# A change to a kernel

A Trainium2 kernel in raw Bass. Each change is traced through the code before it is run; then its result is given, and at the end why.

## The inputs

The reference program's inputs, by name, type and shape:

~~~text
L0_attn_values: float32 [8, 256, 128]
L0_attn_input_weights: float32 [128, 128]
L0_attn_output_weight: float32 [128, 128]
L0_ffn_centroids: float32 [8, 128]
L0_ffn_ln_g: float32 [8, 128]
L0_ffn_ln_b: float32 [8, 128]
L0_ffn_W1: float32 [8, 128, 512]
L0_ffn_b1: float32 [8, 512]
L0_ffn_W2: float32 [8, 512, 128]
L0_ffn_b2: float32 [8, 128]
~~~

## The kernel

This version passes the check below.

~~~python
import concourse.bass as bass
from concourse import mybir
from contextlib import ExitStack
ATTN_STD = (1.0, 2.0, 4.0, 8.0)
ATTN_OFFSET = (-1.0, -2.0, -4.0, -8.0)
def attention_moe_block(nc, x_d, wi_d, wo_d, cent_d, lng_d, lnb_d, w1_d, b1_d, w2_d, b2_d, toep_d, out_d):
    fp32, bf16, f16, i32 = mybir.dt.float32, mybir.dt.bfloat16, mybir.dt.float16, mybir.dt.int32
    u32 = mybir.dt.uint32
    ALU, ACT, AX = mybir.AluOpType, mybir.ActivationFunctionType, mybir.AxisListType
    P = 128
    B, L, D = x_d.shape
    E, _, F = w1_d.shape
    T = B * L
    NT = T // P
    FB = F // P
    CAP = NT + E - 1
    NG = len(ATTN_STD)
    HD = D // (2 * NG)
    HALF = NT // 2
    NB = HALF // 2
    EPS = 1e-5
    S = 64.0
    ROW = D + 4
    CE = D + E
    NR = 2 * E + FB * E
    REGION = T + P
    SPARE = CAP - NT
    NOWHERE = 2 * T
    GT = 4
    rows_dram = nc.dram_tensor("expert_rows", [E * REGION + SPARE * P, ROW], fp32, kind="Internal").ap()
    b2_dram = nc.dram_tensor("b2_parts", [3, E, D], bf16, kind="Internal").ap()
    x_view = x_d.rearrange("b l d -> (b l) d").rearrange("(t p) d -> p t d", p=P)
    out_rows = out_d.rearrange("b l d -> (b l) d")
    ctx = ExitStack()
    with ctx:
        def sb(name, shape, dt=fp32):
            return ctx.enter_context(nc.sbuf_tensor(name, shape, dt))
        def sem(name):
            return ctx.enter_context(nc.semaphore(name))
        bank = [ctx.enter_context(nc.psum_tensor(f"bank{i}", [P, 512], fp32)) for i in range(8)]
        ident = sb("ident", [P, P])
        ones_bf = sb("ones_bf", [P, P], bf16)
        before = sb("before", [P, P], bf16)
        tile_no = sb("tile_no", [1, CAP])
        tile_thr = sb("tile_thr", [P, NT])
        first_wt = sb("first_wt", [P, E])
        region0 = sb("region0", [P, E])
        pad = sb("pad", [P, SPARE, ROW])
        ones_e = sb("ones_e", [P, E])
        eps_t = sb("eps_t", [P, 4])
        cent = sb("cent", [E, D])
        small = sb("small", [NR, D])
        smallT = sb("smallT", [P, NR])
        centring = sb("centring", [P, CE])
        wi = sb("wi", [P, D])
        wo = sb("wo", [P, D])
        wxc = sb("wxc", [P, CE])
        woc = sb("woc", [P, CE])
        toep = sb("toep", [P, NG, 3 * P])
        w1 = sb("w1", [P, E, F])
        w1s = sb("w1s", [P, E * F])
        w1p = w1s[:, :].bitcast(f16).rearrange("p (e f k c) -> p e f k c", e=E, f=FB, k=2)
        w2 = sb("w2", [P, E * FB * D])
        b1s = sb("b1s", [P, E * FB])
        b2 = sb("b2", [E, D])
        b2r = sb("b2r", [E, 2, D])
        b2e = sb("b2e", [E, 3, D], bf16)
        b2p = sb("b2p", [3, 2 * E * F], bf16)
        ones3 = sb("ones3", [3, P], bf16)
        gS = sb("gS", [P, E])
        x = sb("x", [P, NT, D])
        xT = sb("xT", [P, NT, P])
        v = sb("v", [P, NT, D])
        xc = sb("xc", [P, NT, E])
        att = sb("att", [P, 4, NB, D])
        attT = sb("attT", [P, 4, NB, P])
        st1 = sb("st1", [P, NT, 6])
        mv1 = sb("mv1", [P, NT, 2])
        rs1 = sb("rs1", [P, NT])
        sq_junk = sb("sq_junk", [P, D])
        sq_junk2 = sb("sq_junk2", [P, D])
        ssq2 = sb("ssq2", [P, NT])
        ssq = sb("ssq", [P, NT])
        rso = sb("rso", [P, NT])
        x1 = sb("x1", [P, NT, ROW])
        ocr = sb("ocr", [P, NT, E])
        lg = sb("lg", [P, NT, E])
        colsum = sb("colsum", [P, 1])
        csum = sb("csum", [E, 1])
        mx = sb("mx", [P, NT])
        key = sb("key", [P, NT, E])
        hot = sb("hot", [P, 4, 2 * GT + 1, E], bf16)
        base = sb("base", [P, 5, E])
        posf = sb("posf", [P, NT, E])
        pos = sb("pos", [P, NT], i32)
        free_i = sb("free_i", [1, E], i32)
        count = sb("count", [1, E])
        cmpt = sb("cmpt", [1, E, NT])
        ntile = sb("ntile", [1, E])
        tend = sb("tend", [1, E])
        skip = sb("skip", [1, E])
        past = sb("past", [1, CAP, E])
        jump = sb("jump", [1, CAP, E])
        ef = sb("ef", [1, CAP])
        rf = sb("rf", [1, CAP])
        etab = sb("etab", [1, CAP], i32)
        rtab = sb("rtab", [1, CAP], i32)
        xg = sb("xg", [P, CAP, ROW])
        xn = sb("xn", [P, 3, D])
        xh = sb("xh", [P, 2, P], f16)
        xl = sb("xl", [P, 2, P], f16)
        h = sb("h", [P, 3, FB, P])
        z = sb("z", [P, 2, D])
        st3 = sb("st3", [P, 2, 6])
        mv3 = sb("mv3", [P, 2, 2])
        sd3 = sb("sd3", [P, 2])
        rs3 = sb("rs3", [P, 2])
        nm3 = sb("nm3", [P, 2])
        zn = sb("zn", [P, 2, D])
        o = sb("o", [P, CAP, D])
        l_cent, l_small, l_wi, l_wo, l_toep = sem("l_cent"), sem("l_small"), sem("l_wi"), sem("l_wo"), sem("l_toep")
        l_x = [sem(f"l_x{q}") for q in range(4)]
        l_w1 = [sem(f"l_w1{q}") for q in range(2)]
        l_w2, l_b2 = sem("l_w2"), sem("l_b2")
        c_pool, c_dve, c_pad, p_b2, s_b2, l_b2p = (sem("c_pool"), sem("c_dve"), sem("c_pad"), sem("p_b2"), sem("s_b2"),
                                                   sem("l_b2p"))
        p_cent, p_wi, p_T, p_w, p_wo, p_woc, p_smallT = (sem("p_cent"), sem("p_wi"), sem("p_T"), sem("p_w"), sem("p_wo"),
                                                        sem("p_woc"), sem("p_smallT"))
        p_gS, p_w1h, p_w1l, p_b1, p_b1s = (sem("p_gS"), sem("p_w1h"), sem("p_w1l"),
                                                  sem("p_b1"), sem("p_b1s"))
        a_mean, a_st, a_var, a_sd, a_rs = sem("a_mean"), sem("a_st"), sem("a_var"), sem("a_sd"), sem("a_rs")
        a_T, a_Te, a_v, a_ve, a_c, a_ce = (sem("a_T"), sem("a_Te"), sem("a_v"), sem("a_ve"), sem("a_c"), sem("a_ce"))
        a_o, a_sq, a_osd, a_ors, a_x1, a_oc, a_oe = (sem("a_o"), sem("a_sq"), sem("a_osd"), sem("a_ors"),
                                                     sem("a_x1"), sem("a_oc"), sem("a_oe"))
        a_var2, a_sd2, a_row, a_lg = sem("a_var2"), sem("a_sd2"), sem("a_row"), sem("a_lg")
        s_rows, s_pad = sem("s_rows"), sem("s_pad")
        r_key, r_place, r_dve, r_hot, r_rank, r_pos, r_free, r_tab = (sem("r_key"), sem("r_place"), sem("r_dve"), sem("r_hot"), sem("r_rank"), sem("r_pos"),
                                                     sem("r_free"), sem("r_tab"))
        g_x = [sem(f"g_x{i}") for i in range(2)]
        s_out = sem("s_out")
        e_xn, e_xT, e_xh, e_xl, e_h1a, e_h1b, e_ha, e_hb = (
            sem("e_xn"), sem("e_xT"), sem("e_xh"), sem("e_xl"), sem("e_h1a"), sem("e_h1b"),
            sem("e_ha"), sem("e_hb"))
        e_nm = sem("e_nm")
        e_y, e_z, e_st, e_var, e_sd, e_rs, e_zn, e_o = (sem("e_y"), sem("e_z"), sem("e_st"), sem("e_var"),
                                                       sem("e_sd"), sem("e_rs"), sem("e_zn"), sem("e_o"))
        bT = [bank[0], bank[1]]
        bV = [bank[2], bank[3]]
        bC = [bank[4], bank[5]]
        bO = [bank[6], bank[7], bank[2], bank[3]]
        def pair(b):
            return b[:, 0:2 * CE].rearrange("p (t c) -> p t c", c=CE)
        rank = bank[0][:, 0:(GT + 1) * E].rearrange("p (t e) -> p t e", e=E)
        b1_ps = bank[4][:, 0:E * FB]
        psX = [bank[0], bank[1]]
        psHa = [bank[2], bank[3]]
        psHb = [bank[4], bank[5]]
        psY = [bank[6], bank[7]]
        def otiles(n):
            hf, qb, bp = n // 4, (n // 2) % 2, n % 2
            t0 = HALF * hf + qb + 4 * bp
            return t0, t0 + 2
        def gtiles(gr):
            t0 = HALF * (gr // 2) + gr % 2
            return slice(t0, t0 + 7, 2)
        def table_values(table, engine, largest):
            return nc.values_load_multi_w_load_instructions(
                table[0:1, :], engines=(engine,), min_val=0, max_val=largest,
                skip_runtime_bounds_check_because="sums of counts of at most T tokens, cut at the last expert")[1]
        def of_expert(weights, width, offset, first, size):
            last = 4 * (E - 1) * width + first + size
            return weights[:, :].bitcast(mybir.dt.uint8)[:, first:last][:, bass.ds(offset, size)]
        def pad_experts(queue, experts):
            queue.wait_ge(c_pad, 2)
            queue.wait_ge(r_free, 1)
            for e in experts:
                row = queue.value_load(free_i[0:1, e:e + 1], min_val=e * REGION, max_val=e * REGION + T)
                queue.dma_start(rows_dram[bass.ds(row, P), :], pad[:, 0, :]).then_inc(s_pad, 16)
        block = ctx.enter_context(nc.Block())
        @block.sync
        def _(sp):
            def load_x(q):
                sp.dma_start(x[:, 4 * q:4 * q + 4, :], x_view[:, 4 * q:4 * q + 4, :]).then_inc(l_x[q], 16)
            load_x(0)
            sp.dma_start(wi[:, :], wi_d).then_inc(l_wi, 16)
            load_x(1)
            sp.dma_start(toep[:, :, :], toep_d.rearrange("p (g c) -> p g c", g=NG)).then_inc(l_toep, 16)
            load_x(2)
            sp.dma_start(small[0:E, :], lng_d).then_inc(l_small, 16)
            sp.dma_start(small[E:2 * E, :], lnb_d).then_inc(l_small, 16)
            sp.dma_start(small[2 * E:NR, :], b1_d.rearrange("e (f p) -> (e f) p", p=P)).then_inc(l_small, 16)
            load_x(3)
            sp.dma_start(b2[:, :], b2_d).then_inc(l_b2, 16)
            for q in range(2):
                sp.dma_start(w1[:, 4 * q:4 * q + 4, :], w1_d[4 * q:4 * q + 4].rearrange("e d f -> d e f"))\
                    .then_inc(l_w1[q], 16)
            sp.dma_start(w2[:, :].rearrange("p (e f d) -> p e f d", e=E, f=FB),
                         w2_d.rearrange("e (f p) d -> p e f d", p=P)).then_inc(l_w2, 16)
            sp.wait_ge(p_b2, 5)
            sp.dma_start(b2_dram.rearrange("k e d -> e k d"), b2e[:, :, :]).then_inc(s_b2, 16)
            sp.wait_ge(s_b2, 16)
            sp.dma_start(b2p[:, :].rearrange("k (e c) -> k e c", e=E)[:, :, 0:D], b2_dram).then_inc(l_b2p, 16)
            sp.wait_ge(c_pad, 2)
            sp.dma_start(rows_dram[E * REGION:E * REGION + SPARE * P, :].rearrange("(s p) c -> p s c", p=P),
                         pad[:, :, :]).then_inc(s_pad, 16)
            pad_experts(sp, range(0, E // 2))
            sp.wait_ge(r_tab, 2)
            first_row = table_values(rtab, mybir.EngineType.SP, E * REGION + SPARE * P - P)
            sp.wait_ge(s_rows, 16 * NT)
            sp.wait_ge(s_pad, 16 * (E + 1))
            for j in range(CAP):
                if j >= 2:
                    sp.wait_ge(g_x[j % 2], 16 * (j // 2))
                sp.dma_start(xg[:, j, :], rows_dram[bass.ds(first_row[j], P), :]).then_inc(g_x[j % 2], 16)
        @block.gpsimd
        def _(pool):
            g = nc.gpsimd
            g.memset(ident[:, :], 0.0).then_inc(c_pool, 1)
            g.memset(before[:, :], 1.0).then_inc(c_pool, 1)
            pool.wait_ge(c_pool, 2)
            g.affine_select(out=ident[:, :], in_=ident[:, :], compare_op=ALU.not_equal, fill=1.0, base=0,
                            pattern=[[-1, P]], channel_multiplier=1).then_inc(c_pool, 1)
            g.affine_select(out=before[:, :], in_=before[:, :], compare_op=ALU.is_gt, fill=0.0, base=0,
                            pattern=[[1, P]], channel_multiplier=-1).then_inc(c_pool, 1)
            g.iota(tile_no[:, :], pattern=[[1, CAP]], base=0, channel_multiplier=0,
                   allow_small_or_imprecise_dtypes=True).then_inc(c_pool, 1)
            g.iota(tile_thr[:, :], pattern=[[P, NT]], base=0, channel_multiplier=0,
                   allow_small_or_imprecise_dtypes=True).then_inc(c_pool, 1)
            g.iota(first_wt[:, :], pattern=[[-1, E]], base=E, channel_multiplier=0,
                   allow_small_or_imprecise_dtypes=True).then_inc(c_pool, 1)
            g.iota(region0[:, :], pattern=[[REGION, E]], base=0, channel_multiplier=0,
                   allow_small_or_imprecise_dtypes=True).then_inc(c_pool, 1)
            g.iota(x1[:, :, ROW - 1].bitcast(i32), pattern=[[P, NT]], base=0, channel_multiplier=1)\
                .then_inc(c_pool, 1)
            g.memset(pad[:, :, 0:ROW - 1], 0.0).then_inc(c_pad, 1)
            g.iota(pad[:, :, ROW - 1].bitcast(i32), pattern=[[0, SPARE]], base=NOWHERE, channel_multiplier=0)\
                .then_inc(c_pad, 1)
            pool.wait_ge(l_b2, 16)
            g.tensor_scalar(b2r[:, 0, :], b2[:, :], S, 1.0, ALU.mult, ALU.mult).then_inc(p_b2, 1)
            pool.wait_ge(p_b2, 1)
            g.tensor_copy(b2e[:, 0, :], b2r[:, 0, :]).then_inc(p_b2, 1)
            pool.wait_ge(p_b2, 2)
            g.tensor_tensor(b2r[:, 1, :], b2r[:, 0, :], b2e[:, 0, :], ALU.subtract).then_inc(p_b2, 1)
            pool.wait_ge(p_b2, 3)
            g.tensor_copy(b2e[:, 1, :], b2r[:, 1, :]).then_inc(p_b2, 1)
            pool.wait_ge(p_b2, 4)
            g.tensor_tensor(b2e[:, 2, :], b2r[:, 1, :], b2e[:, 1, :], ALU.subtract).then_inc(p_b2, 1)
            for gr in range(4):
                pool.wait_ge(a_mean, 4)
                pool.wait_ge(a_row, gr + 1)
                pool.wait_ge(r_pos, gr + 1)
                for k, t in enumerate(range(NT)[gtiles(gr)]):
                    g.indirect_dma_start(
                        out=rows_dram, out_offset=bass.IndirectOffsetOnAxis(
                            ap=pos[:, 4 * gr + k:4 * gr + k + 1].bitcast(u32), axis=0),
                        in_=x1[:, t, :], in_offset=None).then_inc(s_rows, 16)
            for j in range(CAP):
                pool.wait_ge(e_zn, j + 1)
                g.tensor_tensor(o[:, j, :], zn[:, j % 2, :], xg[:, j, 0:D], ALU.add).then_inc(e_o, 1)
                pool.wait_ge(e_o, j + 1)
                g.indirect_dma_start(out=out_rows, out_offset=bass.IndirectOffsetOnAxis(
                                         ap=xg[:, j, ROW - 1:ROW].bitcast(u32), axis=0),
                                     in_=o[:, j, :], in_offset=None, bounds_check=T - 1, oob_is_err=False)\
                    .then_inc(s_out, 16)
            pool.wait_ge(s_out, 16 * CAP)
        @block.scalar
        def _(act):
            s = nc.scalar
            act.dma_start(cent[:, :], cent_d).then_inc(l_cent, 16)
            act.dma_start(wo[:, :], wo_d).then_inc(l_wo, 16)
            act.wait_ge(c_dve, 4)
            s.activation(sq_junk[:, 0:1], eps_t[:, 0:1], ACT.Sqrt, bias=eps_t[:, 0:1])
            def evac_T(n):
                dst = xT[:, 4 * n:4 * n + 4, :] if n < 4 else attT[:, n - 4, :, :]
                act.wait_ge(a_T, n + 1)
                s.activation(dst, bT[n % 2][:, :].rearrange("p (t c) -> p t c", c=P), ACT.Copy).then_inc(a_Te, 1)
            def sd_1(q):
                act.wait_ge(a_var, 4 * q + 4)
                s.activation(rs1[:, 4 * q:4 * q + 4], mv1[:, 4 * q:4 * q + 4, 1], ACT.Sqrt, bias=eps_t[:, 0:1])\
                    .then_inc(a_sd, 1)
            def evac_C(c):
                act.wait_ge(a_c, c + 1)
                s.activation(att[:, c, :, :], bC[c % 2][:, :].rearrange("p (b d) -> p b d", d=D), ACT.Copy)\
                    .then_inc(a_ce, 1)
            def o_stats(n):
                act.wait_ge(a_o, n + 1)
                for k, t in enumerate(otiles(n)):
                    if 2 * n + k:
                        act.wait_ge(a_sq, 2 * n + k)
                    s.activation(sq_junk[:, :], pair(bO[n % 4])[:, k, 0:D], ACT.Square, accum_out=ssq[:, t:t + 1])\
                        .then_inc(a_sq, 1)
                t0, t1 = otiles(n)
                act.wait_ge(a_sq, 2 * n + 2)
                s.activation(rso[:, t0:t1 + 1:2], ssq[:, t0:t1 + 1:2], ACT.Sqrt, bias=eps_t[:, 0:1], scale=1.0 / D)\
                    .then_inc(a_osd, 1)
            def x1_var(n):
                act.wait_ge(a_x1, 2 * n + 2)
                for k, t in enumerate(otiles(n)):
                    if 2 * n + k:
                        act.wait_ge(a_var2, 2 * n + k)
                    s.activation(sq_junk2[:, :], x1[:, t, 0:D], ACT.Square, bias=mv1[:, t, 0:1], scale=-1.0,
                                 accum_out=ssq2[:, t:t + 1]).then_inc(a_var2, 1)
            def sd_2(gr):
                t0 = HALF * (gr // 2) + gr % 2
                act.wait_ge(a_var2, 4 * gr + 4)
                var = ssq2[:, t0:t0 + 7:2]
                s.activation(x1[:, t0:t0 + 7:2, D + 2], var, ACT.Sqrt, bias=eps_t[:, 1:2], scale=1.0 / (D * S ** 2))\
                    .then_inc(a_sd2, 1)
                s.activation(x1[:, t0:t0 + 7:2, D + 1], var, ACT.Sqrt, bias=eps_t[:, 2:3], scale=(1.0 + EPS) / D)\
                    .then_inc(a_sd2, 1)
            def w1_high(e):
                act.wait_ge(l_w1[e // 4], 16)
                act.wait_ge(p_gS, 1)
                s.activation(w1p[:, e, :, 0, :], w1[:, e, :].rearrange("p (f c) -> p f c", f=FB), ACT.Copy, scale=gS[:, e:e + 1])\
                    .then_inc(p_w1h, 1)
            evac_T(0)
            sd_1(0)
            evac_T(1)
            sd_1(1)
            evac_T(2)
            sd_1(2)
            evac_T(3)
            sd_1(3)
            for e in range(2):
                w1_high(e)
            evac_C(0)
            for e in range(2, 4):
                w1_high(e)
            evac_C(1)
            w1_high(4)
            evac_T(4)
            evac_T(5)
            o_stats(0)
            o_stats(1)
            w1_high(5)
            x1_var(0)
            x1_var(1)
            sd_2(0)
            evac_C(2)
            o_stats(2)
            o_stats(3)
            evac_C(3)
            evac_T(6)
            x1_var(2)
            x1_var(3)
            sd_2(1)
            evac_T(7)
            for n in range(4, 8):
                o_stats(n)
                if n in (5, 7):
                    x1_var(n - 1)
                if n == 5:
                    x1_var(5)
                    sd_2(2)
            x1_var(7)
            sd_2(3)
            w1_high(6)
            w1_high(7)
            pad_experts(act, range(E // 2, E))
            def high(j):
                act.wait_ge(e_xT, j + 1)
                if j >= 2:
                    act.wait_ge(e_h1b, j - 1)
                s.activation(xh[:, j % 2, :], psX[j % 2][:, 0:P], ACT.Copy).then_inc(e_xh, 1)
            def hidden_a(j):
                act.wait_ge(e_h1a, j + 1)
                if j >= 3:
                    act.wait_ge(e_y, j - 2)
                for f in range(3):
                    last = s.activation(h[:, j % 3, f, :], psHa[j % 2][:, f * P:(f + 1) * P], ACT.Relu,
                                        bias=b1s[:, bass.ds(expert[j] * FB + f, 1)])
                last.then_inc(e_ha, 1)
            def sd_3(j):
                act.wait_ge(e_var, j + 1)
                s.activation(sd3[:, j % 2:j % 2 + 1], mv3[:, j % 2, 1:2], ACT.Sqrt, bias=eps_t[:, 3:4])\
                    .then_inc(e_sd, 1)
            def normalised(j):
                act.wait_ge(e_nm, j + 1)
                if j >= 2:
                    act.wait_ge(e_o, j - 1)
                s.activation(zn[:, j % 2, :], z[:, j % 2, :], ACT.Identity, scale=rs3[:, j % 2:j % 2 + 1],
                             bias=nm3[:, j % 2:j % 2 + 1]).then_inc(e_zn, 1)
            act.wait_ge(r_tab, 1)
            expert = table_values(etab, mybir.EngineType.Activation, E - 1)
            act.wait_ge(p_b1s, 1)
            high(0)
            for j in range(CAP + 4):
                if 1 <= j <= CAP:
                    hidden_a(j - 1)
                if j + 1 < CAP:
                    high(j + 1)
                if 4 <= j:
                    normalised(j - 4)
                if 3 <= j < CAP + 3:
                    sd_3(j - 3)
        @block.vector
        def _(dve):
            d = nc.vector
            for k, value in enumerate((EPS, EPS / S ** 2, EPS ** 2, EPS * S ** 2)):
                d.memset(eps_t[:, k:k + 1], value).then_inc(c_dve, 1)
            d.memset(ones3[:, :], 1.0).then_inc(c_dve, 1)
            d.memset(ones_bf[:, :], 1.0).then_inc(c_dve, 1)
            d.memset(ones_e[:, :], 1.0).then_inc(c_dve, 1)
            d.memset(hot[:, :, :], 0.0).then_inc(c_dve, 1)
            def x_rstd(q):
                dve.wait_ge(a_sd, q + 1)
                d.reciprocal(rs1[:, 4 * q:4 * q + 4], rs1[:, 4 * q:4 * q + 4]).then_inc(a_rs, 1)
                dve.wait_ge(a_var, 4 * q + 4)
                d.tensor_copy(x1[:, 4 * q:4 * q + 4, D], mv1[:, 4 * q:4 * q + 4, 0]).then_inc(a_mean, 1)
            def x_stat(t):
                if t % 4 == 0:
                    dve.wait_ge(l_x[t // 4], 16)
                d.bn_stats(st1[:, t, :], x[:, t, :]).then_inc(a_st, 1)
            def x_var(q):
                for t in range(4 * q, 4 * q + 4):
                    dve.wait_ge(a_st, t + 1)
                    d.bn_aggr(mv1[:, t, :], st1[:, t, :]).then_inc(a_var, 1)
            dve.wait_ge(l_cent, 16)
            d.reduce_sum(csum[:, :], cent[:, :], AX.X).then_inc(p_cent, 1)
            x_stat(0)
            dve.wait_ge(p_cent, 1)
            d.tensor_scalar(csum[:, :], csum[:, :], -1.0 / D, None, ALU.mult).then_inc(p_cent, 1)
            x_stat(1)
            dve.wait_ge(p_cent, 2)
            d.tensor_scalar(cent[:, :], cent[:, :], csum[:, 0:1], None, ALU.add).then_inc(p_cent, 1)
            dve.wait_ge(l_wi, 16)
            d.reduce_sum(colsum[:, :], wi[:, :], AX.X).then_inc(p_wi, 1)
            x_stat(2)
            dve.wait_ge(p_wi, 1)
            d.tensor_scalar(colsum[:, :], colsum[:, :], -1.0 / D, None, ALU.mult).then_inc(p_wi, 1)
            x_stat(3)
            dve.wait_ge(p_wi, 2)
            d.tensor_scalar(wi[:, :], wi[:, :], colsum[:, 0:1], None, ALU.add).then_inc(p_wi, 1)
            dve.wait_ge(c_pool, 3)
            d.tensor_scalar(centring[:, 0:D], ident[:, :], -1.0 / D, None, ALU.add).then_inc(p_wo, 1)
            dve.wait_ge(p_T, 1)
            d.tensor_copy(wxc[:, D:CE], bank[7][:, 0:E]).then_inc(p_w, 1)
            d.tensor_copy(centring[:, D:CE], bank[7][:, 0:E]).then_inc(p_wo, 1)
            dve.wait_ge(p_T, 2)
            d.tensor_copy(wxc[:, 0:D], bank[6][:, 0:P]).then_inc(p_w, 1)
            def other_parameters():
                dve.wait_ge(p_T, 3)
                d.tensor_copy(woc[:, :], bank[5][:, 0:CE]).then_inc(p_woc, 1)
                dve.wait_ge(p_T, 4)
                d.tensor_copy(smallT[:, :], bank[4][:, 0:NR]).then_inc(p_smallT, 1)
                dve.wait_ge(p_smallT, 1)
                d.tensor_scalar(gS[:, :], smallT[:, 0:E], S, None, ALU.mult).then_inc(p_gS, 1)
            def values(n):
                dve.wait_ge(a_v, n + 1)
                t0 = 2 * n
                if n % 2 == 0:
                    dve.wait_ge(a_rs, n // 2 + 1)
                src = pair(bV[n % 2])
                d.tensor_tensor(v[:, t0:t0 + 2, :], src[:, :, 0:D],
                                rs1[:, t0:t0 + 2].unsqueeze(2).broadcast_to([P, 2, D]), ALU.mult)
                d.tensor_copy(xc[:, t0:t0 + 2, :], src[:, :, D:CE]).then_inc(a_ve, 1)
            def row_rstd(gr):
                t0 = HALF * (gr // 2) + gr % 2
                dve.wait_ge(a_sd2, 2 * gr + 2)
                d.reciprocal(x1[:, t0:t0 + 7:2, D + 1:D + 3], x1[:, t0:t0 + 7:2, D + 1:D + 3]).then_inc(a_row, 1)
            def over_e(a):
                return a.unsqueeze(2).broadcast_to([P, GT, E])
            def over_t(a):
                return a.unsqueeze(1).broadcast_to([P, GT, E])
            def choose(gr, step):
                logit, k, m = lg[:, gtiles(gr), :], key[:, 4 * gr:4 * gr + 4, :], mx[:, 4 * gr:4 * gr + 4]
                if step:
                    dve.wait_ge(r_key, 4 * gr + step)
                if step == 0:
                    dve.wait_ge(a_lg, 2 * gr + 2)
                    d.reduce_max(m, logit, AX.X).then_inc(r_key, 1)
                elif step == 1:
                    d.tensor_tensor(k, logit, over_e(m), ALU.is_equal).then_inc(r_key, 1)
                elif step == 2:
                    d.tensor_tensor(k, k, over_t(first_wt[:, :]), ALU.mult).then_inc(r_key, 1)
                elif step == 3:
                    d.reduce_max(m, k, AX.X).then_inc(r_key, 1)
                else:
                    d.tensor_tensor(hot[:, gr, GT:2 * GT, :], k, over_e(m), ALU.is_equal).then_inc(r_hot, 1)
            def place(gr, step):
                f, m = posf[:, 4 * gr:4 * gr + 4, :], mx[:, 4 * gr:4 * gr + 4]
                if step >= 2:
                    dve.wait_ge(r_place, 4 * gr + step)
                if step == 0:
                    dve.wait_ge(r_rank, gr + 1)
                    if gr:
                        dve.wait_ge(r_place, 4 * gr - 2)
                    d.tensor_tensor(f, rank[:, 0:GT, :], over_t(base[:, gr, :]), ALU.add).then_inc(r_place, 1)
                elif step == 1:
                    d.tensor_tensor(base[:, gr + 1, :], rank[:, GT, :], base[:, gr, :], ALU.add).then_inc(r_place, 1)
                elif step == 2:
                    d.tensor_tensor(f, f, hot[:, gr, GT:2 * GT, :], ALU.mult).then_inc(r_place, 1)
                elif step == 3:
                    d.reduce_sum(m, f, AX.X).then_inc(r_place, 1)
                else:
                    d.tensor_copy(pos[:, 4 * gr:4 * gr + 4], m).then_inc(r_pos, 1)
            def no_route(step):
                pass
            def residual(n, route):
                t0, t1 = otiles(n)
                two = slice(t0, t1 + 1, 2)
                dve.wait_ge(a_osd, n + 1)
                d.reciprocal(rso[:, two], rso[:, two]).then_inc(a_ors, 1)
                route(0)
                dve.wait_ge(a_ors, n + 1)
                src = pair(bO[n % 4])
                route(1)
                d.tensor_tensor(ocr[:, two, :], src[:, :, D:CE], rso[:, two].unsqueeze(2).broadcast_to([P, 2, E]),
                                ALU.mult).then_inc(a_oe, 1)
                for k, t in enumerate((t0, t1)):
                    d.scalar_tensor_tensor(x1[:, t, 0:D], src[:, k, 0:D], rso[:, t:t + 1], x[:, t, :],
                                           ALU.mult, ALU.add).then_inc(a_x1, 1)
                    route(2 + k)
                dve.wait_ge(a_oe, n + 1)
                d.tensor_tensor(lg[:, two, :], ocr[:, two, :], xc[:, two, :], ALU.add).then_inc(a_lg, 1)
                route(4)
            def x_stats(q):
                for t in range(4 * q, 4 * q + 4):
                    x_stat(t)
                x_var(q)
            def w1_low(e):
                dve.wait_ge(p_w1h, e + 1)
                d.scalar_tensor_tensor(w1p[:, e, :, 1, :], w1[:, e, :].rearrange("p (f c) -> p f c", f=FB),
                                       gS[:, e:e + 1], w1p[:, e, :, 0, :], ALU.mult, ALU.subtract).then_inc(p_w1l, 1)
            x_var(0)
            x_stats(1)
            x_rstd(0)
            values(0)
            values(1)
            x_rstd(1)
            values(2)
            values(3)
            other_parameters()
            x_stats(2)
            x_stats(3)
            x_rstd(2)
            x_rstd(3)
            dve.wait_ge(p_gS, 1)
            w1_low(0)
            w1_low(1)
            for n in range(4, 8):
                values(n)
            w1_low(2)
            w1_low(3)
            dve.wait_ge(c_pool, 9)
            dve.wait_ge(c_dve, 8)
            d.tensor_copy(base[:, 0, :], region0[:, :]).then_inc(r_dve, 1)
            dve.wait_ge(r_dve, 1)
            residual(0, no_route)
            residual(1, no_route)
            for step in range(5):
                choose(0, step)
            row_rstd(0)
            for step in range(5):
                place(0, step)
            residual(2, no_route)
            residual(3, no_route)
            for step in range(5):
                choose(1, step)
            row_rstd(1)
            for step in range(5):
                place(1, step)
            residual(4, no_route)
            residual(5, no_route)
            for step in range(5):
                choose(2, step)
            row_rstd(2)
            residual(6, lambda step: place(2, step))
            residual(7, no_route)
            for step in range(5):
                choose(3, step)
            row_rstd(3)
            for step in range(5):
                place(3, step)
            links = [1]
            def link(ins):
                links[0] += 1
                ins.then_inc(r_dve, 1)
                dve.wait_ge(r_dve, links[0])
            d.tensor_copy(free_i[:, :], base[0:1, 4, :]).then_inc(r_free, 1)
            link(d.tensor_tensor(count[:, :], base[0:1, 4, :], region0[0:1, :], ALU.subtract))
            link(d.tensor_tensor(cmpt[:, :, :], count[:, :].unsqueeze(2).broadcast_to([1, E, NT]),
                                 tile_thr[0:1, :].unsqueeze(1).broadcast_to([1, E, NT]), ALU.is_gt))
            link(d.reduce_sum(ntile[:, :], cmpt[:, :, :], AX.X))
            link(d.tensor_tensor_scan(tend[:, :], ones_e[0:1, :], ntile[:, :], 0.0, ALU.mult, ALU.add))
            link(d.tensor_tensor(past[:, :, :], tend[:, :].unsqueeze(1).broadcast_to([1, CAP, E]),
                                 tile_no[:, :].unsqueeze(2).broadcast_to([1, CAP, E]), ALU.is_le))
            link(d.reduce_sum(ef[:, :], past[:, :, :], AX.X))
            d.tensor_scalar(etab[:, :], ef[:, :], float(E - 1), None, ALU.min).then_inc(r_tab, 1)
            link(d.tensor_scalar(skip[:, :], ntile[:, :], -float(P), float(REGION), ALU.mult, ALU.add))
            link(d.tensor_tensor(jump[:, :, :], past[:, :, :], skip[:, :].unsqueeze(1).broadcast_to([1, CAP, E]),
                                 ALU.mult))
            link(d.reduce_sum(rf[:, :], jump[:, :, :], AX.X))
            d.scalar_tensor_tensor(rtab[:, :], tile_no[:, :], float(P), rf[:, :], ALU.mult, ALU.add)\
                .then_inc(r_tab, 1)
            for e in range(4, E):
                w1_low(e)
            dve.wait_ge(p_b1, E)
            link(d.tensor_tensor(b1s[:, :], b1_ps, smallT[:, 2 * E:NR], ALU.add))
            d.tensor_scalar(b1s[:, :], b1s[:, :], S, None, ALU.mult).then_inc(p_b1s, 1)
            def norm(j):
                dve.wait_ge(g_x[j % 2], 16 * (j // 2 + 1))
                if j >= 3:
                    dve.wait_ge(e_xT, j - 2)
                d.tensor_scalar(xn[:, j % 3, :], xg[:, j, 0:D], xg[:, j, D:D + 1], xg[:, j, D + 1:D + 2],
                                ALU.subtract, ALU.mult).then_inc(e_xn, 1)
            def low(j):
                dve.wait_ge(e_xh, j + 1)
                d.tensor_tensor(xl[:, j % 2, :], psX[j % 2][:, 0:P], xh[:, j % 2, :], ALU.subtract)\
                    .then_inc(e_xl, 1)
            def hidden_b(j):
                dve.wait_ge(e_h1b, j + 1)
                if j >= 3:
                    dve.wait_ge(e_y, j - 2)
                d.tensor_scalar(h[:, j % 3, 3, :], psHb[j % 2][:, 0:P], b1s[:, bass.ds(expert[j] * FB + 3, 1)], 0.0,
                                ALU.add, ALU.max).then_inc(e_hb, 1)
            def output_sum(j):
                dve.wait_ge(e_y, j + 1)
                if j >= 2:
                    dve.wait_ge(e_zn, j - 1)
                d.scalar_tensor_tensor(z[:, j % 2, :], xg[:, j, 0:D], xg[:, j, D + 2:D + 3], psY[j % 2][:, 0:D],
                                       ALU.mult, ALU.add).then_inc(e_z, 1)
            def output_stats(j):
                dve.wait_ge(e_z, j + 1)
                d.bn_stats(st3[:, j % 2, :], z[:, j % 2, :]).then_inc(e_st, 1)
            def output_var(j):
                dve.wait_ge(e_st, j + 1)
                d.bn_aggr(mv3[:, j % 2, :], st3[:, j % 2, :]).then_inc(e_var, 1)
            def output_rstd(j):
                dve.wait_ge(e_sd, j + 1)
                d.reciprocal(rs3[:, j % 2:j % 2 + 1], sd3[:, j % 2:j % 2 + 1]).then_inc(e_rs, 1)
            def output_shift(j):
                dve.wait_ge(e_rs, j + 1)
                d.tensor_scalar(nm3[:, j % 2:j % 2 + 1], mv3[:, j % 2, 0:1], rs3[:, j % 2:j % 2 + 1], -1.0,
                                ALU.mult, ALU.mult).then_inc(e_nm, 1)
            dve.wait_ge(r_tab, 1)
            expert = table_values(etab, mybir.EngineType.DVE, E - 1)
            norm(0)
            norm(1)
            low(0)
            for j in range(CAP + 4):
                if j >= 4:
                    output_rstd(j - 4)
                if 3 <= j < CAP + 3:
                    output_sum(j - 3)
                if j >= 4:
                    output_shift(j - 4)
                if j + 2 < CAP:
                    norm(j + 2)
                if 3 <= j < CAP + 3:
                    output_stats(j - 3)
                if 1 <= j <= CAP:
                    hidden_b(j - 1)
                if 3 <= j < CAP + 3:
                    output_var(j - 3)
                if j + 1 < CAP:
                    low(j + 1)
        @block.tensor
        def _(pe):
            t_ = nc.tensor
            def transposes(n, src, done):
                if n >= 2:
                    pe.wait_ge(a_Te, n - 1)
                for k in range(4):
                    last = t_.transpose(bT[n % 2][:, k * P:(k + 1) * P], src[k], ident[:, :])
                last.then_inc(done, 1)
            def x_T(q):
                pe.wait_ge(l_x[q], 16)
                transposes(q, [x[:, 4 * q + k, :] for k in range(4)], a_T)
            def att_T(n):
                pe.wait_ge(a_ce, n - 3)
                transposes(n, [att[:, n - 4, k, :] for k in range(4)], a_T)
            def project_x(n):
                if n % 2 == 0:
                    pe.wait_ge(a_Te, n // 2 + 1)
                if n >= 2:
                    pe.wait_ge(a_ve, n - 1)
                for k in range(2):
                    last = t_.matmul(pair(bV[n % 2])[:, k, :], xT[:, 2 * n + k, :], wxc[:, :], start=True, stop=True)
                last.then_inc(a_v, 1)
            def attend(c):
                hf, qb = c // 2, c % 2
                if c >= 1:
                    pe.wait_ge(a_ce, c - 1)
                dst = bC[c % 2][:, :].rearrange("p (b u g i) -> p b u g i", b=NB, u=2, g=NG)
                val = v[:, HALF * hf:HALF * (hf + 1), :].rearrange("p (b k) (u g i) -> p k b u g i", k=2, u=2, g=NG)
                for g in range(NG):
                    for kb in range(2):
                        off = P * (1 - kb + qb)
                        last = t_.matmul(dst[:, :, :, g, :], toep[:, g, off:off + P], val[:, kb, :, :, g, :],
                                         start=(kb == 0), stop=(kb == 1))
                last.then_inc(a_c, 1)
            def project_o(n):
                if n % 2 == 0:
                    pe.wait_ge(a_Te, n // 2 + 5)
                if n >= 4:
                    pe.wait_ge(a_x1, 2 * (n - 3))
                    pe.wait_ge(a_oe, n - 3)
                elif n >= 2:
                    pe.wait_ge(a_ve, 8)
                for k in range(2):
                    last = t_.matmul(pair(bO[n % 4])[:, k, :], attT[:, n // 2, 2 * (n % 2) + k, :], woc[:, :],
                                     start=True, stop=True)
                last.then_inc(a_o, 1)
            def ln_b_w1(e):
                if e == 0:
                    pe.wait_ge(a_ce, 4)
                    pe.wait_ge(p_smallT, 1)
                pe.wait_ge(l_w1[e // 4], 16)
                for f in range(FB):
                    last = t_.matmul(b1_ps[:, e * FB + f:e * FB + f + 1], w1[:, e, f * P:(f + 1) * P],
                                     smallT[:, E + e:E + e + 1], start=True, stop=True)
                last.then_inc(p_b1, 1)
            pe.wait_ge(c_pool, 3)
            x_T(0)
            pe.wait_ge(p_cent, 3)
            t_.transpose(bank[7][:, 0:E], cent[:, :], ident[0:E, 0:E]).then_inc(p_T, 1)
            pe.wait_ge(p_wi, 3)
            t_.transpose(bank[6][:, 0:P], wi[:, :], ident[:, :]).then_inc(p_T, 1)
            x_T(1)
            pe.wait_ge(p_wo, 2)
            pe.wait_ge(l_wo, 16)
            t_.matmul(bank[5][:, 0:CE], wo[:, :], centring[:, :], start=True, stop=True).then_inc(p_T, 1)
            pe.wait_ge(p_w, 2)
            for n in range(4):
                project_x(n)
            pe.wait_ge(l_small, 48)
            t_.transpose(bank[4][:, 0:NR], small[:, :], ident[0:NR, 0:NR]).then_inc(p_T, 1)
            x_T(2)
            x_T(3)
            pe.wait_ge(l_toep, 16)
            pe.wait_ge(a_ve, 4)
            pe.wait_ge(p_woc, 1)
            pe.wait_ge(p_smallT, 1)
            attend(0)
            attend(1)
            for n in range(4, 8):
                project_x(n)
            att_T(4)
            att_T(5)
            def ranks(gr):
                pe.wait_ge(r_hot, gr + 1)
                if gr:
                    pe.wait_ge(r_pos, gr)
                    pe.wait_ge(a_Te, 7)
                else:
                    pe.wait_ge(c_pool, 4)
                    pe.wait_ge(c_dve, 8)
                for k in range(GT, 0, -1):
                    t_.matmul(rank[:, :, :], ones_bf[:, :], hot[:, gr, GT - k:2 * GT + 1 - k, :],
                              start=(k == GT), stop=False)
                t_.matmul(rank[:, :, :], before[:, :], hot[:, gr, GT:2 * GT + 1, :], start=False, stop=True)\
                    .then_inc(r_rank, 1)
            for n in range(4):
                project_o(n)
            pe.wait_ge(a_ve, 8)
            attend(2)
            ranks(0)
            attend(3)
            pe.wait_ge(r_place, 2)
            att_T(6)
            att_T(7)
            for n in range(4, 8):
                project_o(n)
                if n == 4:
                    ranks(1)
                    ln_b_w1(0)
            ln_b_w1(1)
            ranks(2)
            ln_b_w1(2)
            ranks(3)
            for e in range(3, E):
                ln_b_w1(e)
            def input_T(j):
                pe.wait_ge(e_xn, j + 1)
                if j >= 2:
                    pe.wait_ge(e_xl, j - 1)
                t_.transpose(psX[j % 2][:, 0:P], xn[:, j % 3, :], ident[:, :]).then_inc(e_xT, 1)
            def up(j):
                pe.wait_ge(e_xl, j + 1)
                if j >= 2:
                    pe.wait_ge(e_ha, j - 1)
                    pe.wait_ge(e_hb, j - 1)
                for f in range(FB):
                    dst = (psHa[j % 2][:, f * P:(f + 1) * P] if f < 3 else psHb[j % 2][:, 0:P])
                    w_high = of_expert(w1s, F, offset[j % 3], 4 * f * P, 2 * P).bitcast(f16)
                    w_low = of_expert(w1s, F, offset[j % 3], 4 * f * P + 2 * P, 2 * P).bitcast(f16)
                    t_.matmul(dst, w_high, xh[:, j % 2, :], start=True, stop=False)
                    t_.matmul(dst, w_high, xl[:, j % 2, :], start=False, stop=False)
                    last = t_.matmul(dst, w_low, xh[:, j % 2, :], start=False, stop=True)
                    if f >= 2:
                        last.then_inc((e_h1a, e_h1b)[f - 2], 1)
            def bias(j):
                if j >= 2:
                    pe.wait_ge(e_z, j - 1)
                t_.matmul(psY[j % 2][:, 0:D], ones3[:, :], of_expert(b2p, F, offset[j % 3], 0, 2 * D).bitcast(bf16),
                          start=True, stop=False)
            def down(j):
                y = psY[j % 2][:, 0:D]
                if j >= CAP - 2:
                    pe.wait_ge(e_ha, j + 1)
                    pe.wait_ge(e_hb, j + 1)
                for f in range(FB):
                    w_block = of_expert(w2, FB * D, offset[j % 3], 4 * f * D, 4 * D).bitcast(fp32)
                    last = t_.matmul(y, h[:, j % 3, f, :], w_block, start=False, stop=(f == FB - 1))
                last.then_inc(e_y, 1)
            pe.wait_ge(r_tab, 1)
            expert = table_values(etab, mybir.EngineType.PE, E - 1)
            pe.wait_ge(p_w1l, E)
            pe.wait_ge(l_w2, 16)
            pe.wait_ge(l_b2p, 16)
            offset = [None] * 3
            input_T(0)
            for j in range(CAP + 2):
                if j + 1 < CAP:
                    input_T(j + 1)
                if j >= 2:
                    bias(j - 2)
                if j < CAP:
                    offset[j % 3] = pe.snap(expert[j] * (4 * F))
                    up(j)
                if j >= 2:
                    down(j - 2)
_INS = ['L0_attn_values', 'L0_attn_input_weights', 'L0_attn_output_weight', 'L0_ffn_centroids', 'L0_ffn_ln_g',
        'L0_ffn_ln_b', 'L0_ffn_W1', 'L0_ffn_b1', 'L0_ffn_W2', 'L0_ffn_b2']
def toeplitz_table(np):
    dist = (np.arange(128)[:, None] - np.arange(384)[None, :] + 128).astype(np.float32)
    parts = []
    for std, off in zip(ATTN_STD, ATTN_OFFSET):
        std, off = np.float32(std), np.float32(off)
        norm = np.float32(1.0 / (float(std) * np.sqrt(2.0 * np.pi)))
        parts.append(norm * np.exp(np.float32(-0.5) * ((dist - off) / std) ** 2))
    return np.stack(parts, 1).reshape(128, -1).astype(np.float32)
def kernel(**inputs):
    import numpy as _np
    import concourse.bacc as _bacc
    from concourse import mybir as _mybir
    from concourse.bass_utils import run_bass_kernel_spmd as _run
    nc = _bacc.Bacc("TRN2", target_bir_lowering=False, num_devices=1)
    arrays, args = {}, []
    for name in _INS:
        a = _np.ascontiguousarray(inputs[name])
        arrays[f"in_{name}_dram"] = a
        args.append(nc.dram_tensor(f"in_{name}_dram", a.shape, _mybir.dt.from_np(a.dtype), kind="ExternalInput").ap())
    table = toeplitz_table(_np)
    arrays["in_toeplitz_dram"] = table
    args.append(nc.dram_tensor("in_toeplitz_dram", table.shape, _mybir.dt.float32, kind="ExternalInput").ap())
    shape = inputs['L0_attn_values'].shape
    args.append(nc.dram_tensor("out_0_dram", shape, _mybir.dt.float32, kind="ExternalOutput").ap())
    attention_moe_block(nc, *args)
    r = _run(nc, [arrays], core_ids=[0])
    return r.results[0]["out_0_dram"]
~~~

## The check

Each version is built for the chip and then run in the instruction-level simulator with its race detector on. The run must end, and the outputs must be finite and agree with the reference within bounds. A version can fail by a data race, a semaphore race, a deadlock, NaN or inf, wrong values, a read of memory that it has not written, or a refusal by the build. The simulator fills memory that was never written with NaN and refuses most reads of bytes that still belong to an earlier tile.

## Change 1, to the kernel above

~~~diff
--- before.py
+++ after.py
@@ -26,6 +26,8 @@
     REGION = T + P
     SPARE = CAP - NT
     NOWHERE = 2 * T
+    LAST = 3
+    WARM = 9
     GT = 4
     rows_dram = nc.dram_tensor("expert_rows", [E * REGION + SPARE * P, ROW], fp32, kind="Internal").ap()
     b2_dram = nc.dram_tensor("b2_parts", [3, E, D], bf16, kind="Internal").ap()
@@ -141,7 +143,7 @@
         e_xn, e_xT, e_xh, e_xl, e_h1a, e_h1b, e_ha, e_hb = (
             sem("e_xn"), sem("e_xT"), sem("e_xh"), sem("e_xl"), sem("e_h1a"), sem("e_h1b"),
             sem("e_ha"), sem("e_hb"))
-        e_nm = sem("e_nm")
+        e_nm, e_olast = sem("e_nm"), sem("e_olast")
         e_y, e_z, e_st, e_var, e_sd, e_rs, e_zn, e_o = (sem("e_y"), sem("e_z"), sem("e_st"), sem("e_var"),
                                                        sem("e_sd"), sem("e_rs"), sem("e_zn"), sem("e_o"))
         bT = [bank[0], bank[1]]
@@ -167,6 +169,11 @@
             return nc.values_load_multi_w_load_instructions(
                 table[0:1, :], engines=(engine,), min_val=0, max_val=largest,
                 skip_runtime_bounds_check_because="sums of counts of at most T tokens, cut at the last expert")[1]
+        def wait_output(engine, j):
+            if j < CAP - LAST:
+                engine.wait_ge(e_o, j + 1)
+            else:
+                engine.wait_ge(e_olast, j - (CAP - LAST) + 1)
         def of_expert(weights, width, offset, first, size):
             last = 4 * (E - 1) * width + first + size
             return weights[:, :].bitcast(mybir.dt.uint8)[:, first:last][:, bass.ds(offset, size)]
@@ -255,9 +262,10 @@
                             ap=pos[:, 4 * gr + k:4 * gr + k + 1].bitcast(u32), axis=0),
                         in_=x1[:, t, :], in_offset=None).then_inc(s_rows, 16)
             for j in range(CAP):
-                pool.wait_ge(e_zn, j + 1)
-                g.tensor_tensor(o[:, j, :], zn[:, j % 2, :], xg[:, j, 0:D], ALU.add).then_inc(e_o, 1)
-                pool.wait_ge(e_o, j + 1)
+                if j < CAP - LAST:
+                    pool.wait_ge(e_zn, j + 1)
+                    g.tensor_tensor(o[:, j, :], zn[:, j % 2, :], xg[:, j, 0:D], ALU.add).then_inc(e_o, 1)
+                wait_output(pool, j)
                 g.indirect_dma_start(out=out_rows, out_offset=bass.IndirectOffsetOnAxis(
                                          ap=xg[:, j, ROW - 1:ROW].bitcast(u32), axis=0),
                                      in_=o[:, j, :], in_offset=None, bounds_check=T - 1, oob_is_err=False)\
@@ -377,7 +385,7 @@
             def normalised(j):
                 act.wait_ge(e_nm, j + 1)
                 if j >= 2:
-                    act.wait_ge(e_o, j - 1)
+                    wait_output(act, j - 2)
                 s.activation(zn[:, j % 2, :], z[:, j % 2, :], ACT.Identity, scale=rs3[:, j % 2:j % 2 + 1],
                              bias=nm3[:, j % 2:j % 2 + 1]).then_inc(e_zn, 1)
             act.wait_ge(r_tab, 1)
@@ -638,13 +646,20 @@
             norm(0)
             norm(1)
             low(0)
+            def output(j):
+                dve.wait_ge(e_zn, j + 1)
+                d.tensor_tensor(o[:, j, :], zn[:, j % 2, :], xg[:, j, 0:D], ALU.add).then_inc(e_olast, 1)
             for j in range(CAP + 4):
+                if j == CAP + 2:
+                    output_sum(j - 3)
                 if j >= 4:
                     output_rstd(j - 4)
-                if 3 <= j < CAP + 3:
+                if 3 <= j < CAP + 2:
                     output_sum(j - 3)
                 if j >= 4:
                     output_shift(j - 4)
+                if j - 5 >= CAP - LAST:
+                    output(j - 5)
                 if j + 2 < CAP:
                     norm(j + 2)
                 if 3 <= j < CAP + 3:
@@ -655,6 +670,7 @@
                     output_var(j - 3)
                 if j + 1 < CAP:
                     low(j + 1)
+            output(CAP - 1)
         @block.tensor
         def _(pe):
             t_ = nc.tensor
@@ -768,9 +784,12 @@
             ln_b_w1(1)
             ranks(2)
             ln_b_w1(2)
+            ln_b_w1(3)
             ranks(3)
-            for e in range(3, E):
+            for e in range(4, E):
                 ln_b_w1(e)
+            for k in range(WARM):
+                t_.matmul(bank[7][:, 0:P], ident[:, :], ident[:, :], start=True, stop=True)
             def input_T(j):
                 pe.wait_ge(e_xn, j + 1)
                 if j >= 2:
~~~

### Trace

1. Diff inventory, in order.
 - Constants `LAST = 3`, `WARM = 9`.
 - New semaphore `e_olast`.
 - New helper `wait_output(engine, j)`: it waits on `e_o` for j below CAP-LAST, else on `e_olast`.
 - Pool output loop: the add into `o` stays only for j < CAP-LAST; the scatter DMA waits through the helper.
 - ACT `normalised`: the guard on `zn` reuse goes through the helper.
 - DVE loop: new `output(j)` adds the last three tiles; `output_sum` of the last tile moves ahead of `output_rstd`; one `output(CAP - 1)` follows the loop.
 - PE: `ln_b_w1(3)` moves ahead of `ranks(3)`; nine matmuls write `bank[7][:, 0:P]`.

2. Sizes. The two `w1` halves of four experts give E=8. `gtiles` steps through HALF=8, so NT=16. CAP = 16+8-1 = 23, and CAP-LAST = 20. Tiles 20, 21, 22 go to DVE; 0..19 stay on Pool. `range(CAP + 4)` is 0..26.

3. Is each tile added exactly once? Pool does j=0..19. DVE's `if j - 5 >= CAP - LAST` fires at j=25 (tile 20) and j=26 (tile 21), and the line after the loop does tile 22. `o[:, j, :]` slots are distinct per tile, so the two engines never write the same bytes. All 23 are covered.

4. Is `output_sum` still run once per tile? `3 <= j < CAP + 2` gives j=3..24, tiles 0..21; `if j == CAP + 2` gives tile 22 at j=25. `output_stats` and `output_var` still run for j=3..25, and stats(22) follows sum(22) in that trip and waits `e_z` ≥ 23. The counts agree.

5. Semaphore thresholds. `e_o` now ends at 20. Its waiters are Pool (≤ 20) and ACT: `normalised(21)` calls `wait_output(act, 19)`, which is `e_o` ≥ 20; `normalised(22)` calls it with 20, which is `e_olast` ≥ 1. Pool waits `e_olast` ≥ 1, 2, 3 for tiles 20, 21, 22. Only DVE increments `e_olast`, by one per add, in queue order. A given value therefore has one possible meaning, and no wait asks for more than arrives.

6. Could the tail deadlock? DVE j=24: rstd(20), sum(21), shift(20), stats(21), var(21). ACT j=24: normalised(20) needs `e_nm` ≥ 21 from shift(20) and `e_o` ≥ 19 from Pool; then sd_3(21) needs var(21). DVE j=25: sum(22) needs `e_y` ≥ 23 and `e_zn` ≥ 21. The latter is normalised(20), which depends on nothing in DVE trip 25.
 For `e_y`, PE `down(22)` at its j=24 needs `e_ha` and `e_hb` of 23, both from trip 23, and `bias(22)` needs `e_z` ≥ 21, from sum(20) in DVE trip 23. Moving sum(22) forward closes no cycle.

7. Continuing: DVE j=25 runs rstd(21) (sd_3(21), ACT trip 24), shift(21), output(20) (`e_zn` ≥ 21, already met), stats(22), var(22). ACT j=25: normalised(21) needs shift(21) and `e_o` ≥ 20; Pool tile 19 needs only `e_zn` ≥ 20. Then sd_3(22) follows var(22).
 DVE j=26: rstd(22), shift(22), then output(21), waiting `e_zn` ≥ 22. ACT j=26: normalised(22) needs shift(22), issued ahead of output(21), and `e_olast` ≥ 1 from trip 25. Finally output(22) waits `e_zn` ≥ 23. Every wait has a producer earlier in the graph.

8. Reuse of two-deep buffers. `zn` slot 0: normalised(20) writes after Pool's add 18; DVE reads it in output(20); normalised(22) overwrites after `e_olast` ≥ 1. Slot 1: normalised(21) overwrites after Pool's add 19; DVE output(21) reads after `e_zn` ≥ 22. `z` slot 0 is overwritten by sum(22) only after `e_zn` ≥ 21, when normalised(20) has read it.
 `rs3` and `nm3` slot 1 are rewritten by rstd(21) and shift(21) after sum(21) waited `e_zn` ≥ 20. Slot 0 is rewritten in trip 26 after sum(22) waited `e_zn` ≥ 21. `mv3` slot 0: var(22) comes after rstd(20) waited `e_sd` ≥ 21, and shift(20) is earlier on DVE and was waited for by normalised(20) through `e_nm`.

9. Pool lost `wait_ge(e_zn, j + 1)` for the last three tiles. Does its scatter still see `xg`'s index column? DVE waited `g_x` in `norm(20..22)`, before the corresponding output; `e_olast` carries that to Pool, as well as the write of `o`. The index column and payload are both ordered.

10. DVE operand legality: `zn`, `xg` and `o` are fp32 SBUF operands starting at partition 0. The Trainium skill's VectorE page warns of a hang for two SBUF inputs that start in different quadrants; these share one. GpSimd contention is a matter of time only.

11. PE reorder: `ln_b_w1(3)` writes `b1_ps` columns 12..15 of bank 4, after e=0 waited `a_ce` ≥ 4, and needs only `l_w1[0]`. `ranks(3)` accumulates in bank 0, a different bank, so its group is undisturbed. The loop from 4 completes `p_b1` at 8.

12. Riskiest place: the nine matmuls carry no wait and write bank 7, which is `bO[1]` and `psY[1]`. Can they hit a read by another engine? The last earlier user is `project_o(5)`; its readers are ACT `o_stats(5)` and DVE `residual(5)`. PE has passed `ranks(3)`, `pe.wait_ge(r_hot, gr + 1)` with gr=3, so `r_hot` ≥ 4, raised by `choose(3, 4)`.
 ACT's squares are waited by `a_sq` ≥ 12 before the Sqrt that raises `a_osd` to 6, on which residual(5) waits. DVE's read into `ocr` is waited by `a_oe` ≥ 6. Its reads for `x1` are waited by ACT x1_var(5) (`a_x1` ≥ 12), then sd_2(2) raises `a_sd2` to 6, which row_rstd(2) waits for before choose(3). All reads therefore finish before the matmuls.

13. Next writer of bank 7: `bias(1)`, `start=True`, later on PE. The PSUM page states that matmuls start and complete in program order, and that a first matmul clears the bits over its bank. The warm values are overwritten, not added, and output_sum(1) waits `e_y` ≥ 2. `ident` was covered by `c_pool` ≥ 3. Output is 128 fp32 columns, 512 bytes, within a bank.

14. Values: the DVE add uses the same fp32 operands as Pool's add. One semaphore is added on top of roughly 83, and no SBUF is added.

15. Weighing: no fault found. The riskiest new access is the warm write to bank 7, closed by `ranks(3)` waiting `r_hot` ≥ 4 behind the whole residual(5) chain. Second is the `zn` handover at tile 22, closed by `e_olast` ≥ 1. The forecast is a pass.

Verdict before the run: it passes the check (chance of passing: 94 in 100).

### Result

The version passed the check.

## Why change 1 passed

A near version failed with a semaphore race:

~~~text
SemaphoreRace: DVE (I-2497) increments semaphore 182:e_o from 20 to 21 and is not ordered after Pool (I-519)'s wait for it >= 20, which can be met by Pool (I-516) (incremented it to 20) and also by this update: on hardware the wait may pass after either.
~~~

From that version to this one (the hunks that bear on the fault; 2 others are left out):

~~~diff
--- before.py
+++ after.py
@@ -143,5 +144,5 @@
             sem("e_xn"), sem("e_xT"), sem("e_xh"), sem("e_xl"), sem("e_h1a"), sem("e_h1b"),
             sem("e_ha"), sem("e_hb"))
-        e_nm = sem("e_nm")
+        e_nm, e_olast = sem("e_nm"), sem("e_olast")
         e_y, e_z, e_st, e_var, e_sd, e_rs, e_zn, e_o = (sem("e_y"), sem("e_z"), sem("e_st"), sem("e_var"),
                                                        sem("e_sd"), sem("e_rs"), sem("e_zn"), sem("e_o"))
@@ -169,4 +170,9 @@
                 table[0:1, :], engines=(engine,), min_val=0, max_val=largest,
                 skip_runtime_bounds_check_because="sums of counts of at most T tokens, cut at the last expert")[1]
+        def wait_output(engine, j):
+            if j < CAP - LAST:
+                engine.wait_ge(e_o, j + 1)
+            else:
+                engine.wait_ge(e_olast, j - (CAP - LAST) + 1)
         def of_expert(weights, width, offset, first, size):
             last = 4 * (E - 1) * width + first + size
@@ -260,5 +266,5 @@
                     pool.wait_ge(e_zn, j + 1)
                     g.tensor_tensor(o[:, j, :], zn[:, j % 2, :], xg[:, j, 0:D], ALU.add).then_inc(e_o, 1)
-                pool.wait_ge(e_o, j + 1)
+                wait_output(pool, j)
                 g.indirect_dma_start(out=out_rows, out_offset=bass.IndirectOffsetOnAxis(
                                          ap=xg[:, j, ROW - 1:ROW].bitcast(u32), axis=0),
@@ -380,5 +386,5 @@
                 act.wait_ge(e_nm, j + 1)
                 if j >= 2:
-                    act.wait_ge(e_o, j - 1)
+                    wait_output(act, j - 2)
                 s.activation(zn[:, j % 2, :], z[:, j % 2, :], ACT.Identity, scale=rs3[:, j % 2:j % 2 + 1],
                              bias=nm3[:, j % 2:j % 2 + 1]).then_inc(e_zn, 1)
@@ -643,5 +649,5 @@
             def output(j):
                 dve.wait_ge(e_zn, j + 1)
-                d.tensor_tensor(o[:, j, :], zn[:, j % 2, :], xg[:, j, 0:D], ALU.add).then_inc(e_o, 1)
+                d.tensor_tensor(o[:, j, :], zn[:, j % 2, :], xg[:, j, 0:D], ALU.add).then_inc(e_olast, 1)
             for j in range(CAP + 4):
                 if j == CAP + 2:
~~~

The place most likely to break is the handover of the output add from Pool (tiles 0 to 19) to DVE (tiles 20 to 22). The near version let DVE's `output` use `.then_inc(e_o, 1)`.

DVE's add of tile 20 waits only for `e_zn` ≥ 21. That follows `normalised(20)`, which needs `e_o` ≥ 19 and says nothing of Pool's add of tile 19. The message names the pair: Pool's increment I-516 to 20 and DVE's I-2497 from 20 to 21, against Pool's wait I-519 for ≥ 20. With Pool at 19, a DVE increment would also make 20, so the wait could pass with tile 19 of `o` unfinished. ACT's `normalised(21)`, waiting for the same value, could overwrite `zn` slot 1 under Pool's read; that consequence was not run.

The deciding rule: an increment that could also satisfy a wait must be ordered after that wait or after the increments that the wait counted.

`.then_inc(e_olast, 1)` leaves Pool as the only incrementer of `e_o`. `wait_output` sends tiles 0 to 19 to `e_o` (thresholds 1 to 20) and tiles 20 to 22 to `e_olast` (1 to 3), for both Pool and ACT. Each count has one producer in queue order. The simulator pass settles nothing about the chip.

The trace in hindsight. The forecast was right. Step 5 decided it: `e_o` ends at 20, `e_olast` is raised by DVE alone, and no wait exceeds what arrives. Steps 6 to 8 supply the order of the tail and the reuse of `zn`, and step 12 closes the unguarded matmuls on bank 7 through `r_hot` ≥ 4. Recounting gives CAP = 23, tiles 20 to 22 on DVE, `a_sq` ≥ 12, `a_x1` ≥ 12, `a_sd2` at 6 and 83 semaphores before the new one. The result settles, for the checker, the `zn` handover at tile 22 and the warm write to bank 7. No step rested on a left-out line.

To carry over. When part of a loop's work moves to another engine, check whether both engines would increment the same semaphore, and whether each increment is ordered, for every wait it could also satisfy, after that wait or after the increments that the wait counted. If it is not, look for a separate semaphore and confirm that every waiter on the moved tiles, buffer-reuse guards included, was switched to it.
